# Hadamard constant tile reduced to one sign, with its PE warm-up and rotation users and the related semaphore bookkeeping

A Trainium2 kernel in raw Bass, reviewed for correctness before it was run.

## The reference

~~~python
import numpy as np
import jax
import jax.numpy as jnp
def _softmax(x, axis=-1):
    return jax.nn.softmax(x, axis=axis)
def _gelu(x):
    return jax.nn.gelu(x, approximate=True)
def _silu(x):
    return jax.nn.silu(x)
def _sigmoid(x):
    return jax.nn.sigmoid(x)
def _layernorm(x, axis=-1, eps=1e-05):
    m = jnp.mean(x, axis=axis, keepdims=True)
    v = jnp.var(x, axis=axis, keepdims=True)
    return (x - m) / jnp.sqrt(v + eps)
def _scatter_add(tgt, idx, src, axis=0):
    return tgt.at[idx].add(src)
def _segment_sum(src, seg, n):
    return jax.ops.segment_sum(src, seg, n)
kernel_name = 'mk_audio_tower_d2_tok_audfeat2048_r4_244dca'
def setup_inputs(seed: int=0):
    np.random.seed(seed)
    _w = jnp.asarray
    def _rec_inputs():
        import jax
        import jax.numpy as jnp
        _rk = jax.random.key(seed)
        x = -0.000520686 + 1.00062 * jax.random.normal(jax.random.fold_in(_rk, 1), (64, 375, 1), jnp.float32)
        return x
    x = _rec_inputs()
    def _L0_tok_setup():
        import jax, jax.numpy as jnp
        import numpy as np
        PATCH_LEN = 128
        D_MODEL = 512
        BATCH = 128
        SEQ_LEN = 4096
        FEATURES = 1
        key = jax.random.key(seed)
        k1, k2, k3 = jax.random.split(key, 3)
        x = jax.random.normal(k1, (BATCH, SEQ_LEN, FEATURES), dtype=jnp.float32)
        W = jax.random.normal(k2, (D_MODEL, PATCH_LEN), dtype=jnp.float32) * (1.0 / np.sqrt(PATCH_LEN))
        b = jax.random.normal(k3, (D_MODEL,), dtype=jnp.float32) * 0.01
        return {'x': x, 'W': W, 'b': b}
    _L0_tok_all = _L0_tok_setup()
    _L0_tok_in = {k: v for k, v in _L0_tok_all.items() if k in ('W', 'b')}
    del _L0_tok_all
    def _L0_attn_setup():
        import jax, jax.numpy as jnp
        import numpy as np
        import math
        EPS = 1e-05
        N_HEAD = 16
        def act_quant(x):
            scale = 127.0 / jnp.clip(jnp.max(jnp.abs(x), axis=-1, keepdims=True), EPS)
            q = jnp.clip(jnp.round(x * scale), -128.0, 127.0) / scale
            return x + jax.lax.stop_gradient(q - x)
        def bit_linear(x, W):
            s = jnp.clip(jnp.mean(jnp.abs(W)), EPS)
            Wq = jnp.clip(jnp.round(W / s), -1.0, 1.0) * s
            Wq = W + jax.lax.stop_gradient(Wq - W)
            return x @ Wq.T
        key = jax.random.key(seed)
        ks = jax.random.split(key, 5)
        B, T, C = (2, 512, 512)
        x = jax.random.normal(ks[0], (B, T, C), dtype=jnp.float32)
        std = 1.0 / math.sqrt(C)
        Wq = jax.random.normal(ks[1], (C, C), dtype=jnp.float32) * std
        Wk = jax.random.normal(ks[2], (C, C), dtype=jnp.float32) * std
        Wv = jax.random.normal(ks[3], (C, C), dtype=jnp.float32) * std
        Wp = jax.random.normal(ks[4], (C, C), dtype=jnp.float32) * std
        return {'x': x, 'Wq': Wq, 'Wk': Wk, 'Wv': Wv, 'Wp': Wp}
    _L0_attn_all = _L0_attn_setup()
    _L0_attn_in = {k: v for k, v in _L0_attn_all.items() if k in ('Wq', 'Wk', 'Wv', 'Wp')}
    del _L0_attn_all
    def _L0_ffn_setup():
        import jax, jax.numpy as jnp
        import numpy as np
        B, T, D, F, E, K = (2, 256, 512, 192, 16, 2)
        key = jax.random.key(seed)
        k0, k1, k2, k3, k4 = jax.random.split(key, 5)
        scale = 0.02
        return {'x': jax.random.normal(k0, (B, T, D), dtype=jnp.float32), 'router_w': jax.random.normal(k1, (D, E), dtype=jnp.float32) * scale, 'gate_w': jax.random.normal(k2, (E, D, F), dtype=jnp.float32) * scale, 'up_w': jax.random.normal(k3, (E, D, F), dtype=jnp.float32) * scale, 'down_w': jax.random.normal(k4, (E, F, D), dtype=jnp.float32) * scale}
    _L0_ffn_all = _L0_ffn_setup()
    _L0_ffn_in = {k: v for k, v in _L0_ffn_all.items() if k in ('router_w', 'gate_w', 'up_w', 'down_w')}
    del _L0_ffn_all
    def _L1_attn_setup():
        import jax, jax.numpy as jnp
        import numpy as np
        EMBED_DIM = 512
        N_HEAD = 16
        N_KV_HEAD = 4
        HEAD_DIM = EMBED_DIM // N_HEAD
        GROUP = N_HEAD // N_KV_HEAD
        SCALE = HEAD_DIM ** (-0.5)
        B, T = (2, 512)
        key = jax.random.key(seed)
        ks = jax.random.split(key, 5)
        s = 0.02
        return {'x': jax.random.normal(ks[0], (B, T, EMBED_DIM), jnp.float32), 'Wq': jax.random.normal(ks[1], (EMBED_DIM, EMBED_DIM), jnp.float32) * s, 'Wk': jax.random.normal(ks[2], (EMBED_DIM, N_KV_HEAD * HEAD_DIM), jnp.float32) * s, 'Wv': jax.random.normal(ks[3], (EMBED_DIM, N_KV_HEAD * HEAD_DIM), jnp.float32) * s, 'Wo': jax.random.normal(ks[4], (EMBED_DIM, EMBED_DIM), jnp.float32) * s}
    _L1_attn_all = _L1_attn_setup()
    _L1_attn_in = {k: v for k, v in _L1_attn_all.items() if k in ('Wq', 'Wk', 'Wv', 'Wo')}
    del _L1_attn_all
    def _L1_ffn_setup():
        import jax, jax.numpy as jnp
        import numpy as np
        HIDDEN = 512
        INTER = 2048
        SCALE = 64.0
        def fwht(x):
            orig_shape = x.shape
            n = orig_shape[-1]
            x = x.reshape(-1, n)
            h = 1
            while h < n:
                x = x.reshape(-1, n // (2 * h), 2, h)
                a, b = (x[:, :, 0, :], x[:, :, 1, :])
                x = jnp.stack([a + b, a - b], axis=2).reshape(-1, n)
                h *= 2
            return (x / jnp.sqrt(jnp.asarray(n, x.dtype))).reshape(orig_shape)
        key = jax.random.key(seed)
        ks = jax.random.split(key, 8)
        inp = jax.random.normal(ks[0], (4, 512, HIDDEN), dtype=jnp.float32)
        SU_ug = jnp.where(jax.random.bernoulli(ks[1], 0.5, (HIDDEN,)), 1.0, -1.0).astype(jnp.float32)
        SU_dp = jnp.where(jax.random.bernoulli(ks[2], 0.5, (INTER,)), 1.0, -1.0).astype(jnp.float32)
        Wscale_ug = jax.random.uniform(ks[3], (2 * INTER,), jnp.float32, 0.5, 1.5)
        Wscale_dp = jax.random.uniform(ks[4], (HIDDEN,), jnp.float32, 0.5, 1.5)
        W_up = jax.random.normal(ks[5], (INTER, HIDDEN), dtype=jnp.float32) * 0.02
        W_gate = jax.random.normal(ks[6], (INTER, HIDDEN), dtype=jnp.float32) * 0.02
        W_down = jax.random.normal(ks[7], (HIDDEN, INTER), dtype=jnp.float32) * 0.02
        return {'input': inp, 'SU_ug': SU_ug, 'SU_dp': SU_dp, 'Wscale_ug': Wscale_ug, 'Wscale_dp': Wscale_dp, 'W_up': W_up, 'W_gate': W_gate, 'W_down': W_down}
    _L1_ffn_all = _L1_ffn_setup()
    _L1_ffn_in = {k: v for k, v in _L1_ffn_all.items() if k in ('SU_ug', 'SU_dp', 'Wscale_ug', 'Wscale_dp', 'W_up', 'W_gate', 'W_down')}
    del _L1_ffn_all
    return {'x': x, 'L0_tok_W': _L0_tok_in['W'], 'L0_tok_b': _L0_tok_in['b'], 'L0_attn_Wq': _L0_attn_in['Wq'], 'L0_attn_Wk': _L0_attn_in['Wk'], 'L0_attn_Wv': _L0_attn_in['Wv'], 'L0_attn_Wp': _L0_attn_in['Wp'], 'L0_ffn_router_w': _L0_ffn_in['router_w'], 'L0_ffn_gate_w': _L0_ffn_in['gate_w'], 'L0_ffn_up_w': _L0_ffn_in['up_w'], 'L0_ffn_down_w': _L0_ffn_in['down_w'], 'L1_attn_Wq': _L1_attn_in['Wq'], 'L1_attn_Wk': _L1_attn_in['Wk'], 'L1_attn_Wv': _L1_attn_in['Wv'], 'L1_attn_Wo': _L1_attn_in['Wo'], 'L1_ffn_SU_ug': _L1_ffn_in['SU_ug'], 'L1_ffn_SU_dp': _L1_ffn_in['SU_dp'], 'L1_ffn_Wscale_ug': _L1_ffn_in['Wscale_ug'], 'L1_ffn_Wscale_dp': _L1_ffn_in['Wscale_dp'], 'L1_ffn_W_up': _L1_ffn_in['W_up'], 'L1_ffn_W_gate': _L1_ffn_in['W_gate'], 'L1_ffn_W_down': _L1_ffn_in['W_down']}
def reference(x, L0_tok_W, L0_tok_b, L0_attn_Wq, L0_attn_Wk, L0_attn_Wv, L0_attn_Wp, L0_ffn_router_w, L0_ffn_gate_w, L0_ffn_up_w, L0_ffn_down_w, L1_attn_Wq, L1_attn_Wk, L1_attn_Wv, L1_attn_Wo, L1_ffn_SU_ug, L1_ffn_SU_dp, L1_ffn_Wscale_ug, L1_ffn_Wscale_dp, L1_ffn_W_up, L1_ffn_W_gate, L1_ffn_W_down):
    import jax
    import jax.numpy as jnp
    def _L0_tok_ref(x, W, b):
        import jax, jax.numpy as jnp
        import numpy as np
        PATCH_LEN = 128
        D_MODEL = 512
        BATCH = 128
        SEQ_LEN = 4096
        FEATURES = 1
        B, S, F = x.shape
        P = PATCH_LEN
        stride = P // 2
        starts = jnp.arange(0, S - P + 1, stride)
        idx = starts[:, None] + jnp.arange(P)
        patches = x[:, idx, :].reshape(B, starts.shape[0], P * F)
        patches = patches[:, :, :P]
        return jnp.einsum('bnp,dp->bnd', patches, W) + b
    def _L0_attn_ref(x, Wq, Wk, Wv, Wp):
        import jax, jax.numpy as jnp
        import numpy as np
        import math
        EPS = 1e-05
        N_HEAD = 16
        def act_quant(x):
            scale = 127.0 / jnp.clip(jnp.max(jnp.abs(x), axis=-1, keepdims=True), EPS)
            q = jnp.clip(jnp.round(x * scale), -128.0, 127.0) / scale
            return x + jax.lax.stop_gradient(q - x)
        def bit_linear(x, W):
            s = jnp.clip(jnp.mean(jnp.abs(W)), EPS)
            Wq = jnp.clip(jnp.round(W / s), -1.0, 1.0) * s
            Wq = W + jax.lax.stop_gradient(Wq - W)
            return x @ Wq.T
        B, T, C = x.shape
        H = N_HEAD
        D = C // H
        xq = act_quant(x)
        def heads(t):
            return t.reshape(B, T, H, D).transpose(0, 2, 1, 3)
        q = act_quant(heads(bit_linear(xq, Wq)))
        k = act_quant(heads(bit_linear(xq, Wk)))
        v = act_quant(heads(bit_linear(xq, Wv)))
        scores = jnp.einsum('bhtd,bhsd->bhts', q, k) * (1.0 / math.sqrt(D))
        w = act_quant(jax.nn.softmax(scores, axis=-1))
        y = act_quant(jnp.einsum('bhts,bhsd->bhtd', w, v))
        y = y.transpose(0, 2, 1, 3).reshape(B, T, C)
        y = act_quant(bit_linear(y, Wp))
        return y
    def _L0_ffn_ref(x, router_w, gate_w, up_w, down_w):
        import jax, jax.numpy as jnp
        import numpy as np
        B, T, D, F, E, K = (2, 256, 512, 192, 16, 2)
        scores = jnp.einsum('btd,de->bte', x, router_w).astype(jnp.float32)
        probs = jax.nn.softmax(scores, axis=-1)
        routing_weights, routing_idx = jax.lax.top_k(probs, K)
        routing_weights = routing_weights / jnp.sum(routing_weights, axis=-1, keepdims=True)
        routing_weights = routing_weights.astype(x.dtype)
        one_hot = jax.nn.one_hot(routing_idx, E, dtype=x.dtype)
        combine = jnp.einsum('btk,btke->bte', routing_weights, one_hot)
        g = jnp.einsum('btd,edf->ebtf', x, gate_w)
        u = jnp.einsum('btd,edf->ebtf', x, up_w)
        h = jax.nn.silu(g) * u
        expert_out = jnp.einsum('ebtf,efd->ebtd', h, down_w)
        out = jnp.einsum('ebtd,bte->btd', expert_out, combine)
        return out
    def _L1_attn_ref(x, Wq, Wk, Wv, Wo):
        import jax, jax.numpy as jnp
        import numpy as np
        EMBED_DIM = 512
        N_HEAD = 16
        N_KV_HEAD = 4
        HEAD_DIM = EMBED_DIM // N_HEAD
        GROUP = N_HEAD // N_KV_HEAD
        SCALE = HEAD_DIM ** (-0.5)
        B, T = (2, 512)
        Bq, Tq, C = x.shape
        q = (x @ Wq).reshape(Bq, Tq, N_HEAD, HEAD_DIM).transpose(0, 2, 1, 3)
        k = (x @ Wk).reshape(Bq, Tq, N_KV_HEAD, HEAD_DIM).transpose(0, 2, 1, 3)
        v = (x @ Wv).reshape(Bq, Tq, N_KV_HEAD, HEAD_DIM).transpose(0, 2, 1, 3)
        k = jnp.repeat(k, GROUP, axis=1)
        v = jnp.repeat(v, GROUP, axis=1)
        scores = jnp.einsum('bhqd,bhkd->bhqk', q, k) * SCALE
        causal = jnp.tril(jnp.ones((Tq, Tq), dtype=bool))
        scores = jnp.where(causal[None, None], scores, jnp.finfo(scores.dtype).min)
        probs = jax.nn.softmax(scores, axis=-1)
        atten = jnp.einsum('bhqk,bhkd->bhqd', probs, v)
        atten = atten.transpose(0, 2, 1, 3).reshape(Bq, Tq, C)
        out = atten @ Wo
        return out
    def _L1_ffn_ref(input, SU_ug, SU_dp, Wscale_ug, Wscale_dp, W_up, W_gate, W_down):
        import jax, jax.numpy as jnp
        import numpy as np
        HIDDEN = 512
        INTER = 2048
        SCALE = 64.0
        def fwht(x):
            orig_shape = x.shape
            n = orig_shape[-1]
            x = x.reshape(-1, n)
            h = 1
            while h < n:
                x = x.reshape(-1, n // (2 * h), 2, h)
                a, b = (x[:, :, 0, :], x[:, :, 1, :])
                x = jnp.stack([a + b, a - b], axis=2).reshape(-1, n)
                h *= 2
            return (x / jnp.sqrt(jnp.asarray(n, x.dtype))).reshape(orig_shape)
        n = SU_ug.shape[0]
        x = input.reshape(-1, n)
        x = fwht(x * SU_ug) / SCALE
        x_up = x @ W_up.T * (Wscale_ug[:INTER] * SCALE)
        x_gate = x @ W_gate.T * (Wscale_ug[INTER:] * SCALE)
        x = jax.nn.silu(x_gate) * x_up
        x = fwht(x * SU_dp) / SCALE
        x = x @ W_down.T * (Wscale_dp * SCALE)
        return x.reshape(input.shape)
    h = _L0_tok_ref(x, L0_tok_W, L0_tok_b)
    h = h + _L0_attn_ref(_layernorm(h, axis=-1), L0_attn_Wq, L0_attn_Wk, L0_attn_Wv, L0_attn_Wp)
    h = h + _L0_ffn_ref(_layernorm(h, axis=-1), L0_ffn_router_w, L0_ffn_gate_w, L0_ffn_up_w, L0_ffn_down_w)
    h = h + _L1_attn_ref(_layernorm(h, axis=-1), L1_attn_Wq, L1_attn_Wk, L1_attn_Wv, L1_attn_Wo)
    h = h + _L1_ffn_ref(_layernorm(h, axis=-1), L1_ffn_SU_ug, L1_ffn_SU_dp, L1_ffn_Wscale_ug, L1_ffn_Wscale_dp, L1_ffn_W_up, L1_ffn_W_gate, L1_ffn_W_down)
    return h
_drawn_inputs = setup_inputs
def setup_inputs(seed=0):
    import zlib
    import numpy as np
    out = dict(_drawn_inputs(seed))
    spreads = {}
    factors = {'L0_tok_b': 4.865,
     'L0_ffn_router_w': 2.884,
     'L0_ffn_gate_w': 2.741,
     'L0_ffn_up_w': 2.699,
     'L0_ffn_down_w': 2.697,
     'L1_attn_Wq': 3.617,
     'L1_attn_Wk': 3.624}
    for name, (base, spread) in spreads.items():
        noise = np.random.default_rng([zlib.crc32(name.encode()), seed]).standard_normal(out[name].shape)
        drawn = base * np.exp(spread * noise) if base else spread * noise
        out[name] = jnp.asarray(drawn.astype(out[name].dtype))
    for name, factor in factors.items():
        out[name] = (out[name] * factor).astype(out[name].dtype)
    return out
~~~

## The kernel before

This version passed the check below.

Parts that the change does not touch are left out, as marked.

~~~python
from contextlib import ExitStack
import concourse.bass as bass
from concourse import mybir
F32, F32R, BF16 = mybir.dt.float32, mybir.dt.float32r, mybir.dt.bfloat16
ALU = mybir.AluOpType
ACT = mybir.ActivationFunctionType
AX = mybir.AxisListType.X
P = 128
TILES = 2
TOK = TILES * P
T = 4
C = 512
KC = C // P
H, D = 16, 32
KV = 4
GRP = H // KV
QKV1 = C + 2 * KV * D
E, F = 16, 192
GU = 2 * F
PAIRS = E // 2
MOE_F32 = 4 * KC * GU + 2 * 3 * C
I = 2048
FC = I // P
FCH = KC * 2 * P
LN_EPS, Q_EPS = 1e-5, 1e-5
MAGIC = 12582912.0
FMAX = 3.4028234663852886e38
K_ID, K_H, K_REP, K_MASK, K_MNEG, K_REV = 0, 128, 256, 768, 832, 896
K_COLS = 912
class Order:
    def __init__(self, eng, sem):
        self.eng, self.sem, self.n, self.of = eng, sem, 0, [0] * TILES
    def mark(self, ins, tile=None):
        ins.then_inc(self.sem, 1)
        self.n += 1
        self.of = [self.n if tile in (None, t) else n for t, n in enumerate(self.of)]
    def settle(self, tile=None):
        self.eng.wait_ge(self.sem, self.n if tile is None else self.of[tile])
def tower(nc, patches, tok_w, tok_b, att_w, router, moe_gu, moe_dn, l1_w, vec_cols, ws_dp, ffn_w,
          down_w, consts, out):
    with ExitStack() as ctx:
        def sb(name, shape, dt=F32, scope=ctx):
            return scope.enter_context(nc.sbuf_tensor(f"s_{name}", shape, dt))
        def sem(name):
            return ctx.enter_context(nc.semaphore(name))
        bank = [ctx.enter_context(nc.psum_tensor(f"bank{i}", [P, 512], F32)) for i in range(8)]
# ... lines 47 to 50 left out
            prod0 = sb("prod0", [P, TILES, T, C], F32, tail_scope)
            tern = [sb(f"tern{m}", [P, KC, C], BF16, tail_scope) for m in range(3)]
        with ExitStack() as tail_scope:
            w1_hi = sb("w1_hi", [P, KC, QKV1], F32R, tail_scope)
            w1_lo = sb("w1_lo", [P, KC, QKV1], F32R, tail_scope)
        sb("tail", [P, FC * FCH - MOE_F32])
        big_raw = sb("big_raw", [P, 4 * KC * C])
        with ExitStack() as raw_scope:
            wd_hi = sb("wd_hi", [P, 4, C], F32R, raw_scope)
            wd_lo = sb("wd_lo", [P, 4, C], F32R, raw_scope)
            half_rotated = sb("half_rotated", [P, 4, TOK], F32, raw_scope)
        l1_raw = sb("l1_raw", [P, KC * QKV1 + KC * C])
        h = sb("h", [P, TILES, C])
        bias = sb("bias", [P, C])
        wsdp = sb("wsdp", [P, C])
        con = sb("con", [P, K_COLS])
        ident = con[:, K_ID:K_ID + P]
        rep_f = con[:, K_REP:K_REP + T * P].rearrange("p (s m) -> p s m", s=T)
        mask = con[:, K_MASK:K_MASK + T * H].rearrange("p (s h) -> p s h", s=T)
        mneg = con[:, K_MNEG:K_MNEG + T * H].rearrange("p (s h) -> p s h", s=T)
        rev = con[:, K_REV:K_REV + E]
        xt_hi = sb("xt_hi", [P, KC, TOK], F32R)
        xt_lo = sb("xt_lo", [P, KC, TOK], F32R)
        ident_b = sb("ident_b", [P, P], BF16)
        had = sb("had", [P, 2, P], F32R)
        ident_r = sb("ident_r", [E, E], F32R)
        rw_hi = sb("rw_hi", [P, KC, E], F32R)
        rw_lo = sb("rw_lo", [P, KC, E], F32R)
        cols = sb("cols", [P, KC + 3 * FC])
        su_c = cols[:, 0:KC]
        sudp_c, wsu_c, wsg_c = (cols[:, KC + n * FC:KC + (n + 1) * FC] for n in range(3))
        stats = sb("stats", [P, TILES, 6])
        mv = sb("mv", [P, TILES, 2])
        vare = sb("vare", [P, TILES])
        fold = bias
        rstd = sb("rstd", [P, TILES])
        router_raw = sb("router_raw", [P, KC, E])
        neg_half = sb("neg_half", [P, 1])
        onesf = sb("onesf", [P, P])
        ld_in, ld_bias, ld_con, ld_small = sem("ld_in"), sem("ld_bias"), sem("ld_con"), sem("ld_small")
        ld_att = [sem(f"ld_att{m}") for m in range(4)]
        ld_gu = [sem(f"ld_gu{s}") for s in range(4)]
        ld_dn = [sem(f"ld_dn{s}") for s in range(2)]
        ld_l1, ld_down = sem("ld_l1"), sem("ld_down")
        ld_ffn = [sem(f"ld_ffn{g}") for g in range(4)]
        stored = sem("stored")
        dve_ord, act_ord, pool_ord = sem("dve_ord"), sem("act_ord"), sem("pool_ord")
        con_ready, pool_con = sem("con_ready"), sem("pool_con")
        emb_done, var_ready, rstd_ready = sem("emb_done"), sem("var_ready"), sem("rstd_ready")
        half_ready, sign_done = sem("half_ready"), sem("sign_done")
        sides_ready = sem("sides_ready")
        abs_done, tot_done, tern_ready = sem("abs_done"), sem("tot_done"), sem("tern_ready")
        qx_ready, qxt_done, qxt_ready, qkv0_done = sem("qx_ready"), sem("qxt_done"), sem("qxt_ready"), sem("qkv0_done")
        kvq_ready, scl_done, krep_done, krep_used = sem("kvq_ready"), sem("scl_done"), sem("krep_done"), sem("krep_used")
        arg_ready, exp_done = sem("arg_ready"), sem("exp_done")
        xn_ready, xnt_done, xt_hi_ready, xt_ready = sem("xn_ready"), sem("xnt_done"), sem("xt_hi_ready"), sem("xt_ready")
        proj_done = sem("proj_done")
        rw_ready, router_t_done, st_copied = sem("rw_ready"), sem("router_t_done"), sem("st_copied")
        router_done, comb_ready, combt_done = sem("router_done"), sem("comb_ready"), sem("combt_done")
        cth_ready, ct_ready = sem("cth_ready"), sem("ct_ready")
        guh_ready, gu_ready, dnh_ready, dn_ready = sem("guh_ready"), sem("gu_ready"), sem("dnh_ready"), sem("dn_ready")
        gu_part, cb_done, dn_done, fold_done = sem("gu_part"), sem("cb_done"), sem("dn_done"), sem("fold_done")
        silu_done, mul_done, h_raw, h_hi, h_ready = sem("silu_done"), sem("mul_done"), sem("h_raw"), sem("h_hi"), sem("h_ready")
        w1h_ready, w1_ready = sem("w1h_ready"), sem("w1_ready")
        qkv1_done, q1_ready, kv1_ready = sem("qkv1_done"), sem("q1_ready"), sem("kv1_ready")
        rep1_done = sem("rep1_done")
        hads_ready, xf_done, xfh_ready, xf_ready = sem("hads_ready"), sem("xf_done"), sem("xfh_ready"), sem("xf_ready")
        fwh_ready, fw_ready, fg_done, fu_done = sem("fwh_ready"), sem("fw_ready"), sem("fg_done"), sem("fu_done")
        fsilu, fglu, fh_hi, fh_ready = sem("fsilu"), sem("fglu"), sem("fh_hi"), sem("fh_ready")
        hd_done, hd_copied, hd_read = sem("hd_done"), sem("hd_copied"), sem("hd_read")
        u_raw, u_hi, u_ready, wdh_ready, wd_ready, down_done = sem("u_raw"), sem("u_hi"), sem("u_ready"), sem("wdh_ready"), sem("wd_ready"), sem("down_done")
        moe_done = sem("moe_done")
        out_ready, pe_wake = sem("out_ready"), sem("pe_wake")
        h_ready0, rw_hi_ready, proj_read = sem("h_ready0"), sem("rw_hi_ready"), sem("proj_read")
        o1h_ready, o1_ready = sem("o1h_ready"), sem("o1_ready")
        XT_BANK = (1, 1, 1, 2, 1)
        WARM, GAP, FILL = (18, 24, 18), 20, 7
        LAST_REP = (2 * T - 1, 1)
        HALF_AT = (1, 1, 2, 3)
        A, B, L, M = {}, {}, {}, {}
        with ExitStack() as s:
            B["gu_hi"] = [sb(f"gu_hi{j}", [P, KC, GU], F32R, s) for j in range(2)]
            B["gu_lo"] = [sb(f"gu_lo{j}", [P, KC, GU], F32R, s) for j in range(2)]
            with ExitStack() as s2:
                A["patches"] = sb("patches", [P, TOK], F32, s2)
                A["tok_w"] = sb("tok_w", [P, C], F32, s2)
                A["tern_p"] = sb("tern_p", [P, KC, C], F32R, s2)
                A["sign"] = [sb(f"sign{j}", [P, KC, C], BF16, s2) for j in range(2)]
                A["rep_b"] = sb("rep_b", [P, T, P], BF16, s2)
                A["asum"] = sb("asum", [P, 4, KC], F32, s2)
                A["sw"] = sb("sw", [P, 4], F32, s2)
                A["half"] = sb("half", [P, 4], F32, s2)
                A["xn"] = sb("xn0", [P, TILES, C], F32, s2)
                A["z"] = sb("z0", [P, TILES, C], F32, s2)
                A["qx"] = sb("qx", [P, TILES, C], BF16, s2)
                A["qxt"] = sb("qxt", [P, TILES, KC, P], BF16, s2)
                A["amax"] = sb("amax0", [P, 4, TILES], F32, s2)
                A["am3"] = sb("am3", [P, TILES, 3, H], F32, s2)
# ... lines 149 to 179 left out
        with ExitStack() as s:
            M["silu"] = [sb(f"fs{j}", [P, TOK], F32, s) for j in range(2)]
            M["h"] = [sb(f"fh{j}", [P, TOK], F32, s) for j in range(2)]
            M["h_hi"] = [sb(f"fhh{j}", [P, TOK], F32R, s) for j in range(4)]
            M["h_lo"] = [sb(f"fhl{j}", [P, TOK], F32R, s) for j in range(4)]
            M["a"] = sb("fa", [P, 2, TOK], F32, s)
            M["u"] = sb("u", [P, 4, TOK], F32, s)
# ... lines 187 to 223 left out
        def over_d(ap):
            return ap.unsqueeze(2).to_broadcast([P, H, D])
        def over_s(ap):
            return ap.unsqueeze(2).to_broadcast([P, TILES, T, H])
        block = ctx.enter_context(nc.Block())
        def tb(t, n):
# ... lines 230 to 233 left out
        def _(sp):
            sp.dma_start(A["patches"][:], patches).then_inc(ld_in, 16)
            sp.dma_start(A["tok_w"][:], tok_w).then_inc(ld_in, 16)
            sp.dma_start(bias[:], tok_b.to_broadcast([P, C])).then_inc(ld_bias, 16)
            sp.dma_start(con[:], consts).then_inc(ld_con, 16)
            for m in range(4):
                sp.dma_start(big_raw[:, m * KC * C:(m + 1) * KC * C], att_w[m]).then_inc(ld_att[m], 16)
            sp.dma_start(cols[:], vec_cols).then_inc(ld_small, 16)
            sp.dma_start(wsdp[:], ws_dp.to_broadcast([P, C])).then_inc(ld_small, 16)
            sp.dma_start(router_raw[:], router).then_inc(ld_small, 16)
            for e in range(2):
# ... lines 245 to 257 left out
                sp.dma_start(moe_dn_raw(p), moe_dn[p]).then_inc(ld_dn[p % 2], 16)
            sp.wait_ge(gu_ready, E)
            sp.wait_ge(dn_ready, PAIRS)
            for g in range(4):
                if g == 2:
                    sp.wait_ge(qkv1_done, 2 * TILES)
                sp.dma_start(ffn_raw[:, 4 * g * FCH:4 * (g + 1) * FCH], ffn_w[g]).then_inc(ld_ffn[g], 16)
            for t in range(TILES):
                sp.wait_ge(out_ready, t + 1)
                sp.dma_start(out[t], h[:, t, :]).then_inc(stored, 16)
            sp.wait_ge(stored, 16 * TILES)
        @block.gpsimd
        def _(pool):
            o = Order(pool, pool_ord)
            def rsqrt(n):
                for t in range(TILES):
                    pool.wait_ge(var_ready, TILES * n + t + 1)
                    pool.tensor_tensor(rstd[:, t:t + 1], vare[:, t:t + 1], neg_half[:], ALU.pow).then_inc(rstd_ready, 1)
            pool.memset(neg_half[:], -0.5).then_inc(pool_con, 1)
            pool.memset(onesf[:], 1.0).then_inc(con_ready, 1)
            pool.wait_ge(ld_con, 16)
            pool.tensor_copy(ident_b[:], ident).then_inc(con_ready, 1)
            pool.tensor_copy(A["rep_b"][:], rep_f).then_inc(con_ready, 1)
            pool.tensor_copy(ident_r[:], ident[0:E, 0:E]).then_inc(con_ready, 1)
            pool.tensor_copy(had[:, 0, :], con[:, K_H:K_H + P]).then_inc(con_ready, 1)
            pool.wait_ge(pool_con, 1)
            rsqrt(0)
            pool.tensor_scalar(had[:, 1, :], con[:, K_H:K_H + P], -1.0, None, ALU.mult).then_inc(con_ready, 1)
            for e in range(2):
                pool.wait_ge(guh_ready, e + 1)
                pool.tensor_tensor(B["gu_lo"][e][:], moe_gu_raw(e), B["gu_hi"][e][:].bitcast(F32), ALU.subtract
                                   ).then_inc(gu_ready, 1)
            pool.wait_ge(sides_ready, 1)
            pool.wait_ge(tern_ready, 3)
            pool.tensor_tensor(A["tern_p"][:], A["sign"][0][:], A["sign"][1][:], ALU.subtract).then_inc(tern_ready, 1)
            pool.wait_ge(rw_hi_ready, 1)
            pool.tensor_tensor(rw_lo[:], router_raw[:], rw_hi[:].bitcast(F32), ALU.subtract).then_inc(rw_ready, 1)
            rsqrt(1)
            pool.wait_ge(ld_down, 16)
            for lo in range(4):
                s0, s1, s2, s3 = (down_raw[:, lo + 4 * i, :] for i in range(4))
                f = fold[:]
                o.settle()
                o.mark(pool.tensor_tensor(f, s0, s2, ALU.add))
                o.mark(pool.tensor_tensor(s2, s0, s2, ALU.subtract))
                o.settle()
                o.mark(pool.tensor_tensor(s0, s1, s3, ALU.add))
                o.mark(pool.tensor_tensor(s3, s1, s3, ALU.subtract))
                o.settle()
                o.mark(pool.tensor_tensor(s1, f, s0, ALU.subtract))
                o.mark(pool.tensor_tensor(s0, f, s0, ALU.add))
                o.settle()
# ... lines 310 to 322 left out
            for k in range(KC):
                for n, sign in enumerate((1.0, -1.0)):
                    pool.tensor_scalar(M["hads"][:, n, k, :], con[:, K_H:K_H + P], su_c[:, k:k + 1], sign,
                                       ALU.mult, ALU.mult).then_inc(hads_ready, 1)
            pool.wait_ge(o1h_ready, 1)
# ... lines 328 to 334 left out
        def _(act):
# ... lines 336 to 377 left out
            act.wait_ge(ld_small, 48)
            act.copy(rw_hi[:], router_raw[:]).then_inc(rw_hi_ready, 1)
            act.wait_ge(half_ready, HALF_AT[3])
            act.wait_ge(tern_ready, 3)
# ... lines 382 to 401 left out
            def hidden_high(e):
                j, q, half = e % 2, e // 2 % 2, rest_half(e)
                act.wait_ge(h_raw, 2 * e + 1)
                if e >= 4 and j == 0:
                    act.wait_ge(dn_done, e // 2 - 1)
                act.copy(B["ht_hi"][q][:, j, :], B["hm"][j][:, 0, :]).then_inc(h_hi, 1)
                act.wait_ge(h_raw, 2 * e + 2)
                act.copy(B["ht_hi"][q][half, 2, :], B["hm"][j][half, 1, :]).then_inc(h_hi, 1)
            xt_high(2)
            xt_high(3)
            act.wait_ge(h_ready0, 2)
            act.wait_ge(router_t_done, 1)
            act.copy(B["scores_t"][:], bank[0][0:E, 0:TOK]).then_inc(st_copied, 1)
# ... lines 415 to 470 left out
            for f in range(FC):
# ... lines 472 to 480 left out
                if f >= 4:
                    act.wait_ge(hd_done, f - 3)
                act.copy(M["h_hi"][f % 4][:], M["h"][j][:]).then_inc(fh_hi, 1)
                for c in wd_of(f):
                    wd_high(c)
                if f % 4 == 3:
                    act.wait_ge(hd_done, f)
                    if f >= 4:
                        act.wait_ge(hd_read, f // 4)
                    act.copy(M["a"][:], tb(0, 3)[:].rearrange("p (i n) -> p i n", i=2)).then_inc(hd_copied, 1)
            wd_high(FC - 5)
            wd_high(FC - 4)
            u_high(FC // 4 - 1)
            for c in range(FC - 3, FC):
                wd_high(c)
        @block.tensor
        def _(pe):
            def transposes(n, src, t):
                pe.wait_ge(xn_ready, n + 1)
                for k in range(KC):
                    last = pe.transpose(tb(t, XT_BANK[n // 2])[:, k * P:(k + 1) * P], src[:, t, k * P:(k + 1) * P], ident)
                last.then_inc(xnt_done, 1)
            def split_products(dst, x, w_hi, w_lo, first=True, last=True):
                x_hi, x_lo = x
                pe.matmul(dst, x_hi, w_hi, start=first, stop=False)
                pe.matmul(dst, x_hi, w_lo, start=False, stop=False)
                return pe.matmul(dst, x_lo, w_hi, start=False, stop=last)
            def xt(k, t):
                return xt_hi[:, k, t * P:(t + 1) * P], xt_lo[:, k, t * P:(t + 1) * P]
            def warm_up(n, spare_bank, count):
                pe.wait_ge(pe_wake, n)
                keep_warm(spare_bank, count)
            def keep_warm(spare_bank, count):
                for _ in range(count):
                    pe.matmul(spare_bank[:, 0:TOK], had[:, 0, :], had[:].rearrange("p i n -> p (i n)"),
                              start=True, stop=True)
            pe.wait_ge(ld_in, 32)
            for t in range(TILES):
                pe.matmul(tb(t, 0)[:], A["patches"][:, t * P:(t + 1) * P], A["tok_w"][:], start=True, stop=True
                          ).then_inc(emb_done, 1)
            def weight_totals(a, b, dst):
                pe.wait_ge(abs_done, b)
                pe.matmul(dst, onesf[:], A["asum"][:, a:b, :], start=True, stop=True).then_inc(tot_done, 1)
            pe.wait_ge(con_ready, 5)
            weight_totals(0, 2, bank[3][:, 0:2 * KC])
            for t in range(TILES):
                pe.wait_ge(qx_ready, t + 1)
                ps = tb(t, 1)[:].bitcast(BF16)
                for k in range(KC):
                    last = pe.transpose(ps[:, k * P:(k + 1) * P], A["qx"][:, t, k * P:(k + 1) * P], ident_b[:])
                last.then_inc(qxt_done, 1)
            weight_totals(2, 3, bank[7][:, 0:KC])
            pe.wait_ge(qxt_ready, 2)
            for m in range(3):
                pe.wait_ge(tern_ready, m + 1)
                for t in range(TILES):
                    for k in range(KC):
                        last = pe.matmul(tb(t, (0, 2, 3)[m])[:], A["qxt"][:, t, k, :], tern[m][:, k, :],
                                         start=(k == 0), stop=(k == KC - 1))
                    last.then_inc(qkv0_done, 1)
            weight_totals(3, 4, bank[5][:, 0:KC])
            pe.wait_ge(kvq_ready, 1)
            for t in range(TILES):
                for s in range(T):
                    at = (t * T + s) * 2 * H
                    last = pe.matmul(bank[1][:, at:at + 2 * H], rep_f[:, s, :], A["g3"][:, t, 1:3, :], start=True, stop=True)
            last.then_inc(scl_done, 1)
            def repeat(n, t):
                if n == 0:
                    pe.wait_ge(kvq_ready, 2 + t)
                if n == 2:
                    pe.wait_ge(kvq_ready, 4 + t)
                if n >= 3:
                    pe.wait_ge(krep_used, rep_count(2 * T - 1, 0) if (n, t) == LAST_REP else rep_count(n - 3, t))
                pe.matmul(rep_bank(n, t)[:], A["rep_b"][:, n % T, :], A["kvq"][:, t, n // T, :],
                          start=True, stop=True).then_inc(krep_done, 1)
            for n in range(T):
                for t in range(TILES):
                    repeat(n, t)
            for t in range(TILES):
                for n in range(T, 2 * T):
                    repeat(n, t)
            pe.wait_ge(con_ready, 6)
            warm_up(1, bank[3], WARM[0])
            for t in range(TILES):
                transposes(t, A["xn"], t)
                keep_warm(bank[3], FILL)
                pe.wait_ge(tern_ready, 4)
                pe.wait_ge(xt_ready, t + 1)
                for k in range(KC):
                    x_hi, x_lo = xt(k, t)
                    pe.matmul(tb(t, 0)[:], x_hi, A["tern_p"][:, k, :], start=(k == 0), stop=False)
                    last = pe.matmul(tb(t, 0)[:], x_lo, A["tern_p"][:, k, :], start=False, stop=(k == KC - 1))
                last.then_inc(proj_done, 1)
                if t == 0:
                    keep_warm(bank[3], GAP)
            transposes(2, B["xn"], 0)
            keep_warm(bank[3], GAP)
            transposes(3, B["xn"], 1)
            keep_warm(bank[3], FILL)
            pe.wait_ge(rw_ready, 1)
            pe.wait_ge(xt_ready, 4)
            for k in range(KC):
                last = split_products(bank[0][0:E, 0:TOK], (rw_hi[:, k, :], rw_lo[:, k, :]), xt_hi[:, k, :], xt_lo[:, k, :],
                                      k == 0, k == KC - 1)
            last.then_inc(router_t_done, 1)
            def combine(e):
                dst = tb(e % 2, 2)[:, TOK:2 * TOK]
                one_e = ident_r[:, e:e + 1].to_broadcast([E, P])
                pe.matmul(dst, one_e, B["ct_hi"][:], start=True, stop=False)
                pe.matmul(dst, one_e, B["ct_lo"][:], start=False, stop=True).then_inc(cb_done, 1)
            def gu(e, parts=range(3)):
                j = e % 2
# ... lines 594 to 597 left out
                for n in parts:
                    dst = tb(j, n + 1)[:, 0:TOK]
                    for k in range(KC):
                        w_hi = B["gu_hi"][j][:, k, n * P:(n + 1) * P]
                        w_lo = B["gu_lo"][j][:, k, n * P:(n + 1) * P]
                        pe.matmul(dst, w_hi, xt_hi[:, k, :], start=(k == 0), stop=False)
                        pe.matmul(dst, w_hi, xt_lo[:, k, :], start=False, stop=False)
                        last = pe.matmul(dst, w_lo, xt_hi[:, k, :], start=False, stop=(k == KC - 1))
                    last.then_inc(gu_part, 1)
                    if n == 1 and e >= 2:
# ... lines 608 to 646 left out
            for t in range(TILES):
# ... lines 648 to 653 left out
                for s in range(T):
                    pe.matmul(tb(t, s // 2)[:, s % 2 * 256:s % 2 * 256 + 256], rep_f[:, s, :], L["kv"][:, t, :],
                              start=True, stop=True).then_inc(rep1_done, 1)
            warm_up(3, bank[3], WARM[2])
            transposes(6, L["xn"], 0)
# ... lines 659 to 674 left out
            for i in range(KC):
                dst = tb(i // 2, 2)[:, i % 2 * TOK:(i % 2 + 1) * TOK]
                for k in range(KC):
                    sign = bin(i & k).count("1") % 2
                    pe.matmul(dst, M["hads"][:, sign, k, :], xt_hi[:, k, :], start=(k == 0), stop=False)
                    last = pe.matmul(dst, M["hads"][:, sign, k, :], xt_lo[:, k, :], start=False, stop=(k == KC - 1))
                if i % 2 == 1:
                    last.then_inc(xf_done, 1)
            pe.wait_ge(xf_ready, 2)
            def ffn_gu(f):
                j = f % 2
                pe.wait_ge(fw_ready, f + 1)
                if f >= 2:
                    pe.wait_ge(fsilu, f - 1)
                    pe.wait_ge(fglu, f - 1)
                for n, done in ((0, fg_done), (1, fu_done)):
                    dst = tb(j, n)[:, 0:TOK]
                    for k in range(KC):
                        w_hi, w_lo = (M[w][j][:, k, n * P:(n + 1) * P] for w in ("w_hi", "w_lo"))
                        pe.matmul(dst, w_hi, M["xf_hi"][:, k, :], start=(k == 0), stop=False)
                        pe.matmul(dst, w_hi, M["xf_lo"][:, k, :], start=False, stop=False)
                        last = pe.matmul(dst, w_lo, M["xf_hi"][:, k, :], start=False, stop=(k == KC - 1))
                    last.then_inc(done, 1)
            def rotate(f):
                pe.wait_ge(fh_ready, f + 1)
                if f >= 4 and f % 4 < 2:
                    pe.wait_ge(hd_read if f % 2 else hd_copied, f // 4)
                dst = tb(f % 2, 3)[:, f % 4 // 2 * TOK:(f % 4 // 2 + 1) * TOK]
                pe.matmul(dst, had[:, 0, :], M["h_hi"][f % 4][:], start=True, stop=False)
                pe.matmul(dst, had[:, 0, :], M["h_lo"][f % 4][:], start=False, stop=True).then_inc(hd_done, 1)
            def down_tile(c, t):
                x = tuple(M[n][c // 4 % 2][:, c % 4, t * P:(t + 1) * P] for n in ("u_hi", "u_lo"))
                return split_products(tb(t, 2)[:], x, wd_hi[:, c % 4, :], wd_lo[:, c % 4, :], c == 0, c == FC - 1)
            def down(c):
                pe.wait_ge(wd_ready, c + 1)
                pe.wait_ge(u_ready, u_count(c))
                for t in range(TILES):
                    last = down_tile(c, t)
                last.then_inc(down_done, 1)
            for f in range(FC):
                ffn_gu(f)
                if f >= 1:
                    rotate(f - 1)
                if f >= 7:
                    down(f - 7)
            rotate(FC - 1)
            for c in range(9, FC - 4):
                down(c)
            for t in range(TILES):
                for c in range(FC - 4, FC):
                    if t == 0:
                        pe.wait_ge(wd_ready, c + 1)
                        pe.wait_ge(u_ready, u_count(c))
                    last = down_tile(c, t)
                last.then_inc(down_done, 1)
        @block.vector
        def _(dve):
            o = Order(dve, dve_ord)
            def moments(t):
# ... lines 734 to 737 left out
                o.settle(t)
                dve.tensor_scalar(vare[:, t:t + 1], mv[:, t, 1:2], LN_EPS, None, ALU.add).then_inc(var_ready, 1)
            def normalised(n, t, xn):
                dve.wait_ge(rstd_ready, TILES * n + t + 1)
# ... lines 742 to 751 left out
            def weight_scales(a, b, src):
# ... lines 753 to 756 left out
                o.settle()
                dve.tensor_scalar(A["half"][:, a:b], sw, 0.5, None, ALU.mult).then_inc(half_ready, 1)
            dve.wait_ge(ld_bias, 16)
            for t in range(TILES):
# ... lines 761 to 766 left out
            for t in range(TILES):
                o.settle(t)
                o.mark(dve.tensor_reduce(am[:, 0, t:t + 1], A["xn"][:, t, :], AX, ALU.max, apply_absolute_value=True), t)
            o.settle()
            o.mark(dve.tensor_scalar(am[:, 1, :], am[:, 0, :], Q_EPS, None, ALU.max))
            o.settle()
            o.mark(dve.reciprocal(am[:, 2, :], am[:, 1, :]))
            o.mark(dve.tensor_scalar(am[:, 3, :], am[:, 1, :], 1.0 / 127.0, None, ALU.mult))
            o.settle()
            for t in range(TILES):
# ... lines 777 to 789 left out
            dve.wait_ge(abs_done, 2)
            dve.tensor_reduce(A["asum"][:, 2, :], att_raw[2], AX, ALU.add, apply_absolute_value=True).then_inc(abs_done, 1)
            ternary(0)
            dve.wait_ge(tot_done, 2)
# ... lines 794 to 797 left out
            am3, g3, f3, c3 = A["am3"], A["g3"], A["f3"], A["c3"]
            o.mark(dve.tensor_tensor(c3[:], A["sw"][:, 0:3].unsqueeze(1).to_broadcast([P, TILES, 3]),
                                     am[:, 3, :].unsqueeze(2).to_broadcast([P, TILES, 3]), ALU.mult))
            for m in range(3):
                for t in range(TILES):
                    dve.wait_ge(qkv0_done, 2 * m + t + 1)
                    o.mark(dve.tensor_reduce(am3[:, t, m, :], heads(tb(t, (0, 2, 3)[m])[:]), AX, ALU.max,
                                             apply_absolute_value=True))
            dve.wait_ge(tot_done, 3)
            weight_scales(3, 4, bank[5][:, 0:KC])
            o.settle()
            c3b = c3[:].unsqueeze(3).to_broadcast([P, TILES, 3, H])
            o.mark(dve.tensor_tensor(am3[:], am3[:], c3b, ALU.mult))
            o.settle()
            o.mark(dve.tensor_scalar(am3[:], am3[:], Q_EPS, None, ALU.max))
            o.settle()
            o.mark(dve.reciprocal(f3[:], am3[:]))
            dve.tensor_scalar(g3[:], am3[:], 1.0 / 127.0, None, ALU.mult).then_inc(kvq_ready, 1)
            o.settle()
            o.mark(dve.scalar_tensor_tensor(f3[:], f3[:], 127.0, c3b, ALU.mult, ALU.mult))
            o.settle()
            dve.wait_ge(abs_done, 4)
            for m in range(3):
# ... lines 821 to 830 left out
                if m:
                    dve.wait_ge(kvq_ready, 2 * m + 1)
            o.mark(dve.tensor_scalar(sh[:, 5], g3[:, :, 0, :], float(D) ** -0.5, None, ALU.mult))
            def over_keys(ap):
                return ap.rearrange("p t s h -> p t h s")
# ... lines 836 to 874 left out
            o.settle()
            o.mark(dve.tensor_scalar(sh[:, 3], sh[:, 3], Q_EPS, None, ALU.max))
            o.settle()
            o.mark(dve.reciprocal(sh[:, 4], sh[:, 3]))
            o.mark(dve.tensor_scalar(sh[:, 3], sh[:, 3], 1.0 / 127.0, None, ALU.mult))
            o.settle()
            o.mark(dve.tensor_tensor(sc[:, 1], sc[:, 0], over_s(sh[:, 4]), ALU.mult))
# ... lines 882 to 889 left out
            for t in range(TILES):
# ... lines 891 to 899 left out
                o.settle(t)
                o.mark(dve.tensor_reduce(a[:, 0, :], heads(y[:, t, :]), AX, ALU.max, apply_absolute_value=True), t)
                o.settle(t)
                if t == 0:
                    dve.sem_inc(pe_wake, 1)
                o.mark(dve.tensor_scalar(a[:, 0, :], a[:, 0, :], Q_EPS, None, ALU.max), t)
                o.settle(t)
                o.mark(dve.reciprocal(a[:, 1, :], a[:, 0, :]), t)
                o.mark(dve.tensor_scalar(a[:, 2, :], a[:, 0, :], 1.0 / 127.0, None, ALU.mult), t)
                o.settle(t)
                o.mark(dve.tensor_scalar(a[:, 1, :], a[:, 1, :], 127.0, None, ALU.mult), t)
                o.settle(t)
                o.mark(dve.tensor_tensor(heads(z[:, t, :]), heads(y[:, t, :]), over_d(a[:, 1, :]), ALU.mult), t)
# ... lines 913 to 918 left out
            for t in range(TILES):
                m = am[:, :, t:t + 1]
                dve.wait_ge(proj_done, t + 1)
                o.mark(dve.tensor_reduce(m[:, 0], tb(t, 0)[:], AX, ALU.max, apply_absolute_value=True), t)
                if t == 0:
                    xt_low(1)
# ... lines 925 to 929 left out
                o.mark(dve.reciprocal(m[:, 2], m[:, 1]), t)
                o.mark(dve.tensor_scalar(m[:, 3], m[:, 1], 1.0 / 127.0, None, ALU.mult), t)
                o.settle(t)
                o.mark(dve.tensor_scalar(m[:, 2], m[:, 2], 127.0, sw, ALU.mult, ALU.mult), t)
                o.settle(t)
                o.mark(dve.tensor_scalar(z[:, t, :], tb(t, 0)[:], m[:, 2], MAGIC, ALU.mult, ALU.add), t)
                o.settle(t)
                o.mark(dve.tensor_scalar(z[:, t, :], z[:, t, :], -MAGIC, None, ALU.add), t)
                o.settle(t)
                dve.scalar_tensor_tensor(h[:, t, :], z[:, t, :], m[:, 3], h[:, t, :], ALU.mult, ALU.add
                                         ).then_inc(h_ready0, 1)
                dve.wait_ge(h_ready0, t + 1)
                moments(t)
            xt_low(2)
# ... lines 944 to 954 left out
            def over_e(ap):
                return ap.unsqueeze(2).to_broadcast([P, TILES, E])
            rev2 = rev.unsqueeze(1).to_broadcast([P, TILES, E])
            dve.wait_ge(router_done, 1)
            scores = bank[4][:, 0:TILES * E].rearrange("p (t e) -> p t e", t=TILES)
# ... lines 960 to 991 left out
            for e in range(E):
# ... lines 993 to 1006 left out
                if j == 0:
                    dn_low(e // 2)
                dve.wait_ge(h_hi, 2 * e + 2)
                dve.tensor_tensor(B["ht_lo"][q][:, j, :], hm[:, 0, :], B["ht_hi"][q][:, j, :].bitcast(F32), ALU.subtract
                                  ).then_inc(h_ready, 1)
# ... lines 1012 to 1027 left out
            def rep(t, s, part):
                at = s % 2 * 256 + part * KV * D
                return tb(t, s // 2)[:, at:at + KV * D].rearrange("p (g d) -> p g d", g=KV) \
                    .unsqueeze(2).to_broadcast([P, KV, GRP, D])
            def over_tiles(ap):
                return ap.unsqueeze(1).to_broadcast([P, TILES, T, H])
            sc, sh, prod = L["sc"], L["sh"], L["prod"]
            for t in range(TILES):
# ... lines 1036 to 1047 left out
            for t in range(TILES):
                for s in range(T):
                    w = sc[:, 0, t, s, :].rearrange("p (g r) -> p g r", g=KV).unsqueeze(3).to_broadcast([P, KV, GRP, D])
                    o.mark(dve.tensor_tensor(grouped(prod[:, t, s, :]), rep(t, s, 1), w, ALU.mult), t)
                    if t == 0 and s == 0:
# ... lines 1053 to 1080 left out
            def within_pairs(g):
                dve.wait_ge(hd_copied, g + 1)
                dve.wait_ge(hd_done, 4 * g + 4)
                odd = tb(1, 3)[:].rearrange("p (i n) -> p i n", i=2)
                o.mark(dve.tensor_tensor(half_rotated[:, 0:2], M["a"][:], odd, ALU.add))
# ... lines 1086 to 1104 left out
            for f in range(FC):
# ... lines 1106 to 1112 left out
                dve.wait_ge(fh_hi, f + 1)
                dve.tensor_tensor(M["h_lo"][f % 4][:], M["h"][j][:], M["h_hi"][f % 4][:].bitcast(F32), ALU.subtract
                                  ).then_inc(fh_ready, 1)
                if f >= 4 and f % 4 < 3:
# ... lines 1117 to 1146 left out
def kernel(**inputs):
# ... lines 1148 to 1184 left out
    args = {n: nc.dram_tensor(n, v.shape, mybir.dt.from_np(v.dtype), kind="ExternalInput").ap()
            for n, v in arrays.items()}
    out = nc.dram_tensor("out", (TILES, P, C), F32, kind="ExternalOutput").ap()
# ... lines 1188 to 1191 left out
~~~

## The change

The `had` constant no longer keeps a negated copy, because the signed factors of the feed-forward rotation are built separately in `hads`. The tile becomes `[P, P]`, and one GpSimd instruction and its `con_ready` increment go away. The warm-up matmuls keep their 256-column width by reading the single copy twice through a broadcast access pattern. The PE wait for a sixth `con_ready` and the `proj_read` semaphore are dropped as no longer needed.

~~~diff
--- before.py
+++ after.py
@@ -71,9 +71,9 @@
         rev = con[:, K_REV:K_REV + E]
         xt_hi = sb("xt_hi", [P, KC, TOK], F32R)
         xt_lo = sb("xt_lo", [P, KC, TOK], F32R)
         ident_b = sb("ident_b", [P, P], BF16)
-        had = sb("had", [P, 2, P], F32R)
+        had = sb("had", [P, P], F32R)
         ident_r = sb("ident_r", [E, E], F32R)
         rw_hi = sb("rw_hi", [P, KC, E], F32R)
         rw_lo = sb("rw_lo", [P, KC, E], F32R)
         cols = sb("cols", [P, KC + 3 * FC])
@@ -120,9 +120,9 @@
         hd_done, hd_copied, hd_read = sem("hd_done"), sem("hd_copied"), sem("hd_read")
         u_raw, u_hi, u_ready, wdh_ready, wd_ready, down_done = sem("u_raw"), sem("u_hi"), sem("u_ready"), sem("wdh_ready"), sem("wd_ready"), sem("down_done")
         moe_done = sem("moe_done")
         out_ready, pe_wake = sem("out_ready"), sem("pe_wake")
-        h_ready0, rw_hi_ready, proj_read = sem("h_ready0"), sem("rw_hi_ready"), sem("proj_read")
+        h_ready0, rw_hi_ready = sem("h_ready0"), sem("rw_hi_ready")
         o1h_ready, o1_ready = sem("o1h_ready"), sem("o1_ready")
         XT_BANK = (1, 1, 1, 2, 1)
         WARM, GAP, FILL = (18, 24, 18), 20, 7
         LAST_REP = (2 * T - 1, 1)
@@ -278,12 +278,11 @@
             pool.wait_ge(ld_con, 16)
             pool.tensor_copy(ident_b[:], ident).then_inc(con_ready, 1)
             pool.tensor_copy(A["rep_b"][:], rep_f).then_inc(con_ready, 1)
             pool.tensor_copy(ident_r[:], ident[0:E, 0:E]).then_inc(con_ready, 1)
-            pool.tensor_copy(had[:, 0, :], con[:, K_H:K_H + P]).then_inc(con_ready, 1)
+            pool.tensor_copy(had[:], con[:, K_H:K_H + P]).then_inc(con_ready, 1)
             pool.wait_ge(pool_con, 1)
             rsqrt(0)
-            pool.tensor_scalar(had[:, 1, :], con[:, K_H:K_H + P], -1.0, None, ALU.mult).then_inc(con_ready, 1)
             for e in range(2):
                 pool.wait_ge(guh_ready, e + 1)
                 pool.tensor_tensor(B["gu_lo"][e][:], moe_gu_raw(e), B["gu_hi"][e][:].bitcast(F32), ALU.subtract
                                    ).then_inc(gu_ready, 1)
@@ -511,10 +510,10 @@
                 pe.wait_ge(pe_wake, n)
                 keep_warm(spare_bank, count)
             def keep_warm(spare_bank, count):
                 for _ in range(count):
-                    pe.matmul(spare_bank[:, 0:TOK], had[:, 0, :], had[:].rearrange("p i n -> p (i n)"),
-                              start=True, stop=True)
+                    pe.matmul(spare_bank[:, 0:TOK].rearrange("p (i n) -> p i n", i=2), had[:],
+                              had[:].unsqueeze(1).to_broadcast([P, 2, P]), start=True, stop=True)
             pe.wait_ge(ld_in, 32)
             for t in range(TILES):
                 pe.matmul(tb(t, 0)[:], A["patches"][:, t * P:(t + 1) * P], A["tok_w"][:], start=True, stop=True
                           ).then_inc(emb_done, 1)
@@ -559,9 +558,8 @@
                     repeat(n, t)
             for t in range(TILES):
                 for n in range(T, 2 * T):
                     repeat(n, t)
-            pe.wait_ge(con_ready, 6)
             warm_up(1, bank[3], WARM[0])
             for t in range(TILES):
                 transposes(t, A["xn"], t)
                 keep_warm(bank[3], FILL)
@@ -699,10 +697,10 @@
                 pe.wait_ge(fh_ready, f + 1)
                 if f >= 4 and f % 4 < 2:
                     pe.wait_ge(hd_read if f % 2 else hd_copied, f // 4)
                 dst = tb(f % 2, 3)[:, f % 4 // 2 * TOK:(f % 4 // 2 + 1) * TOK]
-                pe.matmul(dst, had[:, 0, :], M["h_hi"][f % 4][:], start=True, stop=False)
-                pe.matmul(dst, had[:, 0, :], M["h_lo"][f % 4][:], start=False, stop=True).then_inc(hd_done, 1)
+                pe.matmul(dst, had[:], M["h_hi"][f % 4][:], start=True, stop=False)
+                pe.matmul(dst, had[:], M["h_lo"][f % 4][:], start=False, stop=True).then_inc(hd_done, 1)
             def down_tile(c, t):
                 x = tuple(M[n][c // 4 % 2][:, c % 4, t * P:(t + 1) * P] for n in ("u_hi", "u_lo"))
                 return split_products(tb(t, 2)[:], x, wd_hi[:, c % 4, :], wd_lo[:, c % 4, :], c == 0, c == FC - 1)
             def down(c):
~~~

## The check

The check is the build for the chip, then a run in the instruction-level simulator with its race detector on. The run must end, and the outputs must be finite and agree with the reference within bounds. The ways it can end:

A. it passes
B. a data race: two accesses to the same memory (SBUF, PSUM or DRAM) that nothing orders, a PSUM bank conflict among them
C. a semaphore race: a wait that different increments can meet, or an increment or clear that is not ordered with a wait and can change what the wait sees
D. deadlock or hang: instructions wait on each other for ever, whether the build finds the cycle, the simulator stops, or the run times out
E. NaN or inf turns up in an output or on the way
F. wrong values: finite, but they differ from the reference by more than the check allows
G. a read of memory that was never written or still holds another tile's data, or an access out of bounds
H. the build refuses the kernel: no space, an operand or instruction that the hardware rules do not allow, or a check of the builder such as low-precision accumulation
I. the chip stops the program with an error

## The review, before the run

**`con_ready` counts.** Before the change GpSimd posted six increments: `onesf`, `ident_b`, `rep_b`, `ident_r`, `had[:, 0, :]`, then `had[:, 1, :]` after `rsqrt(0)`. Now there are five, and the last is `pool.tensor_copy(had[:], con[:, K_H:K_H + P])`. PE still executes `pe.wait_ge(con_ready, 5)` before its first `weight_totals`. All five come from one engine and 5 is now the maximum, so the wait needs every one of them. The only wait for 6 that is shown is removed. A wait for 6 in a left-out line would hang, but `had[:, 1, :]` had no shown reader other than `keep_warm`.

**`had`: written by GpSimd, read by PE.** The readers are `keep_warm` and `rotate`. Both come later in PE program order than the wait for 5, which now covers the whole tile. `had` is never rewritten.

**What else the removed wait ordered.** `con_ready` 6 also implied that `rsqrt(0)` was done, and so that DVE's first two `var_ready` increments were posted. PE learns of later DVE work from `qx_ready`, whose producers follow `normalised` and its wait on `rstd_ready`. `warm_up(1, ...)` additionally waits for `pe_wake`, which DVE raises well into attention after `o.settle(t)`. Nothing that PE reads loses its order.

**`bank[3]` as spare bank.** The warm-up still writes columns 0:256 at the same points in the PE stream, with `start=True, stop=True`. Earlier users of the bank (weight totals, qkv products, repeats) are separated from it by the same `krep_used` and `pe_wake` waits. Later users start their own groups as before. The contents change from H·[H, -H] to H·[H, H], which is finite and has no shown consumer.

**Shapes of the new matmul.** `had[:].unsqueeze(1).to_broadcast([P, 2, P])` goes `[128,128]` to `[128,1,128]` to `[128,2,128]`, the idiom already used for `rev`. The destination `bank[3][:, 0:256]` viewed as `p i n` is `[128,2,128]`. That gives 256 columns on both sides, or 1 KiB of one 2 KiB bank, within the one-bank limit of the Trainium skill's "PSUM — Partial Sum Buffer" page. Partitions still come from dim 0, and the step of zero is in a free dimension.

**Operand rules.** Three-dimensional moving operands already pass, for example `A["g3"][:, t, 1:3, :]`. A zero-step F32R operand already passes as the stationary `one_e`. A zero-step F32R moving operand is new here. Its innermost run is 128 contiguous elements, so a refusal is unlikely. The tile is still written as F32R by the copy, so its producer dtype is unchanged.

**`rotate`.** `had[:]` equals the old `had[:, 0, :]`: same `[128,128]` values and same accumulation flags. Numerics are unchanged.

**Signed rotation.** The `hads` build takes `con[:, K_H:K_H + P]` with `su_c` and `sign`. It never read the negated half of `had`.

**SBUF layout.** `had` shrinks from 1024 to 512 bytes per partition, so tensors allocated after it move by 512 bytes. The A/B and M scopes, and anything else overlaid after `had`, move together, so their relative overlaps stay. `big_raw`, `tail` and `l1_raw` are allocated earlier and do not move. No alignment is disturbed and space only grows.

**GpSimd stream.** Dropping one instruction lets the `gu_lo` work start slightly sooner, but it still waits for `guh_ready`. `pool_con` still protects `neg_half`.

**`proj_read`.** No shown line waits on it or increments it. DVE's reads of `tb(t, 0)` are tracked with `o.mark`, and the router's write to `bank[0]` follows `xt_ready` 4. A use in a left-out line would be a name error at build.

The least trusted place is the new `keep_warm` operand pair, followed by unseen uses of `had[:, 0, :]` or `proj_read`.

Chances: A 92%, B 1.5%, C 0.5%, D 1%, E 0.5%, F 0.5%, G 0.5%, H 3%, I 0.5%.

Forecast: A

## The result

The version passed the check.

## Which parts matter

Each of these was run through the same check:

- the change without its part at lines 124 to 124 (from `h_ready0, rw_hi_ready, proj_read = sem("h_ready0"), sem("rw_hi_ready")`) of the kernel before: passed the check
- the change without its part at lines 515 to 516 (from `pe.matmul(spare_bank[:, 0:TOK], had[:, 0, :], had[:].rearrange("p i n `) of the kernel before: was refused by the build ("IndexError: too many indices for AP: access pattern is 2-dimensional, but 3 were indexed /   line 495, in tower: @block.tensor /   line 562, in _: warm_up(1, bank[3], WARM[0])")
- the change without its part at lines 703 to 704 (from `pe.matmul(dst, had[:, 0, :], M["h_hi"][f % 4][:], start=True, stop=Fal`) of the kernel before: was refused by the build ("IndexError: too many indices for AP: access pattern is 2-dimensional, but 3 were indexed /   line 1186, in kernel: tower(nc, out=out, **args) /   line 495, in tower: @block.tensor")

## Why

The change is a storage reduction whose readers all needed only the positive half of `had`, or a 256-column operand that carries no result. It holds for these reasons.

**The semaphore count matches the new number of increments.** GpSimd now posts `con_ready` five times: for `onesf`, `ident_b`, `rep_b`, `ident_r`, and `pool.tensor_copy(had[:], con[:, K_H:K_H + P])`. PE executes `pe.wait_ge(con_ready, 5)` before the first `weight_totals`. Five is the whole total, so that wait cannot pass before the `had` copy has posted. `keep_warm` and `rotate` come after it in PE program order, and no shown line writes `had` again.

The slip that would have hurt is removing the sixth increment while leaving `pe.wait_ge(con_ready, 6)`. In code order that wait stood just before `warm_up(1, bank[3], WARM[0])`, and no instruction would remain to raise the count past 5. PE would stop there, so `proj_done` would not be raised and DVE's `dve.wait_ge(proj_done, t + 1)` could not be met. This was not run.

**The removed wait carried no other ordering that PE used.** The sixth increment also came after `rsqrt(0)` in GpSimd's stream. The first warm-up still waits for `pe_wake`, which DVE raises late in the first attention. The transposes that follow still wait for `xn_ready`. The passing run with the race detector agrees.

**Every index into `had` was moved to two dimensions.** The runs decide this point. With the `keep_warm` part put back as it was, the build refused with "IndexError: too many indices for AP: access pattern is 2-dimensional, but 3 were indexed". With the `rotate` part put back, the same IndexError appeared. A missed reader of `had[:, 0, :]` on the built path would therefore have been a build error, not a silent wrong value. The clean build shows that none was missed.

**The warm-up matmul keeps its width.** The new moving operand `had[:].unsqueeze(1).to_broadcast([P, 2, P])` is 128 by 2 by 128. The destination `spare_bank[:, 0:TOK].rearrange("p (i n) -> p i n", i=2)` has the same shape and covers 256 fp32 columns, half of one bank. The repeat is a step of zero in a later dimension. That fits the operand form on the Trainium skill's "SBUF — State Buffer" page: partitions come from dim 0, and later dims are element steps. A plain `had[:]` against `spare_bank[:, 0:TOK]` would have paired 128 columns with 256; that was not run.

**The values that count are the same.** `rotate` used `had[:, 0, :]`, and `had[:]` holds the same copied constants. The two matmuls keep `start=True, stop=False` and `start=False, stop=True`. The signed products for the feed-forward input come from `M["hads"]`, which GpSimd builds from `con` and `su_c`, so they never needed the negated copy. No shown line reads the warm-up output.

**The memory shift is harmless.** `had` loses 512 bytes per partition, so later allocations move down together. The overlaid regions `tail`, `big_raw` and `l1_raw` are allocated earlier and stay in place.

**The `proj_read` removal is tidying.** The version that kept its declaration also passed.

No run tried the new moving operand of `keep_warm` against a flat view of the destination, though the passing kernel already pairs a flat destination with the three-dimensional `A["g3"][:, t, 1:3, :]`. No run tried the increment and the wait separately.

## On a chip

The simulator pass does not show that the repeated-read warm-up still holds the PE clock up as the old two-half operand did. The Trainium skill's "TensorE: Matmul & The Clock Gate" page ties that clock to recent PE activity, but nothing shown measures this operand on a chip, and at stake would be speed rather than values.

## The review in hindsight

The forecast was right. The deciding step was the count: "All five come from one engine and 5 is now the maximum, so the wait needs every one of them", together with the observation that the only shown wait for 6 was removed. The check of what else that wait ordered closed the race suspicion through `pe_wake`.

The review named the new `keep_warm` operand pair as the least trusted place and gave H only 3%. The build accepted the zero-step F32R moving operand. It listed unseen uses of `had[:, 0, :]` as a second doubt without saying that such a use would be refused at build. The runs with a part left out show that it is refused, with an IndexError, so a stale three-index use on the built path could not have survived as wrong values.

The reading of `proj_read` as unused is borne out by the clean build without its declaration; the run that kept the declaration passed too.

## What to carry to other kernels

When a constant tile loses a slice, recount the increments on its ready semaphore, compare every wait with the new total, and ask what else a removed wait had ordered. When the tile also loses a dimension, a reader left with more indices than the tile has dimensions is refused by the build, as two runs here show; a shorter old index was not tried, so look for those as well as at the counts. Where a broadcast view replaces stored copies, compare the operand's shape with the destination's dim by dim and confirm that the repeat lies in a free dimension.
